# A change to a kernel

A Trainium2 kernel in raw Bass. Each change is traced through the code before it is run; then its result is given, and at the end why.

## The inputs

From the reference program:

~~~python
kernel_name = 'mk_lm_tower_d1_tok_ids768_r4_bb73b2'
~~~

The reference program's inputs, by name, type and shape:

~~~text
x: int32 [64, 128]
L0_tok_emb: float32 [50257, 192]
L0_attn_W_qkv: float32 [192, 4608]
L0_attn_b_qkv: float32 [4608]
L0_attn_W_proj: float32 [1536, 192]
L0_attn_b_proj: float32 [192]
L0_ffn_switch_w: float32 [192, 8]
L0_ffn_switch_b: float32 [8]
L0_ffn_w1: float32 [8, 192, 768]
L0_ffn_b1: float32 [8, 768]
L0_ffn_w2: float32 [8, 768, 192]
L0_ffn_b2: float32 [8, 192]
~~~

## The kernel

This version passes the check below. Parts that the changes do not touch are left out, as marked.

~~~python
from contextlib import ExitStack
import concourse.bass as bass
from concourse import mybir
ALU = mybir.AluOpType
ACT = mybir.ActivationFunctionType
AX = mybir.AxisListType
F32 = mybir.dt.float32
F16 = mybir.dt.float16
BF16 = mybir.dt.bfloat16
I32 = mybir.dt.int32
I16 = mybir.dt.int16
U16 = mybir.dt.uint16
U8 = mybir.dt.uint8
P = 128
B, T = 64, 128
N = B * T
D = 192
HEADS = 8
HD = HEADS * D
DH = D // 2
DT = D // 3
TQ = HD // P
GT = T // HEADS
G = N // GT
TG = G // P
CG = P // GT
UNIT = 2
CU = P // UNIT
CHUNKS = (G + 1 + CG - 1) // CG
E = 8
F = 768
FC = F // P
CAP = int(1.25 * N / E)
HALF = GT // 2
MS = 4
MU = MS * CG
FILLS = 8
EPS = 1e-5
RB = 8
NB = B // RB
NOWHERE = 65536.0
PAD = 65535
NCOL = 28
TILE = 32
SLOTS = 12 * TILE
SPARE = 3
GID, RANKZ, KIND = GT, GT + 1, GT + 2
FROM = GT + 4
BIG = FROM + GT
BYTES = BIG + 2
PAY = BYTES + 2 * T
def build(nc, x, emb, w_qkv, b_qkv, w_proj, b_proj, sw, sb_, w1, b1, w2, b2, out):
    ctx = ExitStack()
    with ctx:
        def sb(name, shape, dt=F32):
            return ctx.enter_context(nc.sbuf_tensor(name, shape, dt))
        def sem(name):
            return ctx.enter_context(nc.semaphore(name))
        bx_d = nc.dram_tensor("bx_d", (CHUNKS * P, 2 * D + 1), F32, kind="Internal").ap()
# ... lines 60 to 62 left out
        AREA = 2 * 3 * HD
# ... lines 64 to 67 left out
        XT_R = 11 * HD // 2
# ... lines 69 to 77 left out
        WORK = 8192
# ... lines 79 to 95 left out
        reset_g = sb("reset_g", [P, TG, GT])
        c128 = sb("c128", [P, 1])
        lag_off = sb("lag_off", [P, NB])
        gid_h = sb("gid_h", [P, TG], F16)
        row_i = sb("row_i", [P, 8], I32)
        pcol = sb("pcol", [P, 1])
        halfm = sb("halfm", [P, 1])
        cst = sb("cst", [P, 8])
        m16 = sb("m16", [P, CHUNKS + 1])
        flags = sb("flags", [P, CHUNKS + 1])
        iota_q8 = sb("iota_q8", [MU, 2])
        slot_of = sb("slot_of", [MU, 2])
        unit_of = sb("unit_of", [MU, HEADS, GT], BF16)
        unit_of_k = sb("unit_of_k", [MU, GT, HEADS], BF16)
        units = sb("units", [MU, HEADS, GT], BF16)
        others = sb("others", [MU, MS, P], BF16)
        sides = sb("sides", [MU, 2, P], BF16)
        nbq = sb("nbq", [MU, 2], BF16)
        q8r = sb("q8r", [MU, 1])
        warm = sb("warm", [1, 1])
        minus_half = sb("minus_half", [P, 1])
        x_u = sb("x_u", [P, T], U16)
        x_pad = sb("x_pad", [P, 2 * T], U16)
        nk = sb("nk", [P, B], I32)
        lagm = sb("lagm", [P, B], I32)
        m4 = sb("m4", [P, TG, GT])
        pos4 = sb("pos4", [P, TG, GT])
        cum = sb("cum", [P, TG, GT])
        plc = sb("plc", [P, TG, GT])
        cls = sb("cls", [P, 3, TG], F16)
        clf = sb("clf", [P, TG])
# ... lines 127 to 145 left out
        mult = sb("mult", [P, 1])
# ... lines 147 to 162 left out
        xft = sb("xft", [DH + 1, 2, P])
        st = sb("st", [P, 12])
        st2 = sb("st2", [P, 12])
        rt = sb("rt", [P, 40])
# ... lines 167 to 187 left out
        banks = [ctx.enter_context(nc.psum_tensor(f"bank{i}", [P, 512], F32)) for i in range(8)]
# ... lines 189 to 217 left out
        SCANS = ((0, 4), (4, 6), (6, 7), (7, 8))
        used = [0]
        def cut(base, n):
            a = used[0]
            used[0] += n
            assert used[0] <= base.shape[1]
            return base[:, a:a + n]
# ... lines 225 to 239 left out
        VP = used[0]
# ... lines 241 to 290 left out
        s_order = sem("s_order")
        s_mask = sem("s_mask")
# ... lines 293 to 309 left out
        s_sides = sem("s_sides")
        s_var = sem("s_var")
# ... lines 312 to 383 left out
        def _(sp):
# ... lines 385 to 415 left out
            for i in range(FILLS):
                rows = N // FILLS
                sp.dma_start(out_rows[i * rows:(i + 1) * rows, :].rearrange("(p r) d -> p r d", p=P),
                             bz.rearrange("p (r d) -> p r d", r=1).to_broadcast([P, rows // P, D])).then_inc(s_fill_out, 16)
            sp.wait_ge(s_fill_out, 16 * FILLS)
            sp.sem_inc(s_filled, CHUNKS)
# ... lines 422 to 424 left out
                sp.wait_ge(s_yo_mm, j * 4 + 4)
                sp.sem_inc(s_sp_steps, 1)
                sp.dma_start(bx[:, 0:2 * D + 1], bx_d[bass.ds(j * P, P), :]).then_inc(s_cur_in, 16)
            sp.wait_ge(s_cur_in, n * 16 + 16)
            sp.sem_inc(s_sp_steps, 1)
            sp.wait_ge(s_fill_out, 16 * FILLS)
            sp.nop()
        @block.gpsimd
        def _(pool):
            def iota(out_, pattern, base, mult_):
                return pool.iota(out_, pattern, base=base, channel_multiplier=mult_, allow_small_or_imprecise_dtypes=True)
            iota(row_i[:, 0:1], [[0, 1]], 0, 1)
            pool.memset(c128[:, :], 128.0)
            pool.memset(slot_i[:, :], int(NOWHERE))
            pool.drain().then_inc(s_rows_set, 1)
            iota(unit_of[:, :, :], [[0, HEADS], [1, GT // UNIT], [0, UNIT]], 0, 0)
            iota(unit_of_k[:, :, :], [[1, GT // UNIT], [0, UNIT * HEADS]], 0, 0)
            iota(others[:, :, :], [[1, MS], [0, P]], 0, 0)
            iota(iota_q8[:, :], [[MU, 2]], 0, 1)
            iota(lag_off[:, :], [[2 * RB, NB]], -2 * RB * (NB - 1), 0)
            pool.drain().then_inc(s_mask, 1)
            iota(ibase[0:B, :], [[1, B]], 1, 0)
            iota(ibase[B:2 * B, :], [[1, B]], 1 + B, 0)
            pool.drain()
            pool.memset(reset_g[:, :, :], 1.0)
            pool.memset(ones_h[:, :], 1.0)
            pool.memset(ident_h[:, :], 0.0)
            pool.memset(ident[:, :], 0.0)
            pool.memset(ones[:, :], 1.0)
            pool.drain()
            pool.affine_select(out=ident[:, :], in_=ident[:, :], compare_op=ALU.not_equal, fill=1.0, base=0,
                               pattern=[[-1, P]], channel_multiplier=1)
            pool.memset(reset_g[:, :, 0:1], 0.0)
            pool.affine_select(out=ident_h[:, :], in_=ident_h[:, :], compare_op=ALU.not_equal, fill=1.0, base=0,
                               pattern=[[-1, P]], channel_multiplier=1)
            pool.drain()
            for h in range(2):
                pool.affine_select(out=before_h[B * h:B * (h + 1), :].rearrange("p (h b) -> p h b", h=2),
                                   in_=ones_h[B * h:B * (h + 1), :].rearrange("p (h b) -> p h b", h=2),
                                   compare_op=ALU.is_gt, fill=0.0, base=-h, pattern=[[1, 2], [2, B]], channel_multiplier=-2)
                iota(gid_h[B * h:B * (h + 1), :], [[1, TG]], 1 + TG * h, 2 * TG)
            pool.drain()
            pool.drain().then_inc(s_order, 1)
            pool.tensor_copy(pay[:, :, GID], gid_h[:, :])
            pool.memset(lead_h[:, :], 0.0)
            pool.memset(pay[:, :, KIND + 1], 0.0)
            pool.memset(pay[:, :, BIG + 1], 0.0)
            iota(iota_ru[:, :], [[1, CU], [0, UNIT]], 1, 0)
            iota(iota_rb[:, :], [[CG, CG], [0, GT]], 1, 0)
            iota(iota_1h[:, :], [[1, P]], 1, 0)
            iota(iota_c[:, :, :], [[0, 2], [1, T]], 1, 0)
            iota(iota_f[:, :], [[1, P]], 0, 0)
            iota(iota_s[:, :], [[1, SLOTS]], 0, 0)
            iota(pcol3[:, :], [[P, 3]], 0, 1)
            iota(limits[:, :, :], [[0, E], [TILE, SPARE]], TILE, 0)
            pool.memset(ends[:, :, :], 0.0)
            pool.memset(spill[:, 0, :], float(E - 1))
            pool.drain()
            pool.memset(ends[:, :, SPARE - 1:SPARE], 1.0)
            pool.memset(bx[:, D:D + 1], 1.0)
            pool.affine_select(out=lower_h[:, :], in_=ones_h[:, :], compare_op=ALU.is_gt, fill=0.0, base=0,
                               pattern=[[1, P]], channel_multiplier=-1)
            iota(pcol[:, :], [[0, 1]], 0, 1)
            pool.affine_select(out=lead_h[:, :].rearrange("p (h u) -> p h u", h=2), in_=lead_h[:, :].rearrange("p (h u) -> p h u", h=2),
                               compare_op=ALU.not_equal, fill=1.0, base=0, pattern=[[0, 2], [-UNIT, CU]], channel_multiplier=1)
            pool.memset(m16[:, :], 0.0)
            pool.memset(flags[:, :], 0.0)
            pool.memset(zero0[:, :], 0.0)
            pool.memset(cz[:, :], 0.0)
            pool.drain()
            pool.memset(halfm[0:CU, :], -2.0)
            pool.memset(halfm[CU:P, :], -1.0)
            pool.drain()
            pool.memset(minus_half[:, :], -0.5)
            pool.memset(first[:, :], 0.0)
            pool.drain()
            pool.memset(xft[DH:DH + 1, 0, :], 1.0)
            pool.drain()
            pool.memset(m16[0:1, 0:1], float(GT))
            pool.memset(flags[:, 0:1], 1.0)
            pool.memset(first[0:1, :], 1.0)
            pool.drain().then_inc(s_consts, 1)
            def deviation(s, count):
                pool.wait_ge(s_var, count)
                pool.sem_inc(s_pool_steps, 1)
                pool.tensor_tensor(s[:, 8:9], s[:, 9:10], minus_half[:, :], ALU.pow).then_inc(s_dev, 1)
            pool.wait_ge(s_counts, 1)
            n = pool.value_load(counts_i[0:1, 0:1], min_val=1, max_val=CHUNKS)
            with pool.Fori(0, n) as c:
                pool.wait_ge(s_id, c + 1)
                pool.sem_inc(s_pool_steps, 1)
                pool.indirect_dma_start(emb_t[:, :], None, emb, bass.IndirectOffsetOnAxis(ap=idi[:, 0:1], axis=0)).then_inc(s_moved, 16)
                pool.memset(q_row, -1.0).then_inc(s_q_row, 1)
                pool.drain()
                deviation(st, c * 2 + 1)
                deviation(st2, c * 2 + 2)
            def chunk_out(i):
                pool.indirect_dma_start(out_parts, bass.IndirectOffsetOnAxis(ap=slot_i[:, i:i + 1], axis=0), yo[:, 4 * i * D:4 * (i + 1) * D], None,
                                        bounds_check=4 * G - 1, oob_is_err=False).then_inc(s_moved, 16)
# ... lines 524 to 562 left out
        def _(se):
# ... lines 564 to 567 left out
            se.dma_start(wsw_s[DH:DH + 1, 0, :], sb_.rearrange("(o n) -> o n", o=1)).then_inc(s_small_in, 16)
            se.dma_start(wproj_s[:, :, :], w_proj.rearrange("(t p) d -> p t d", p=P)).then_inc(s_wproj_in, 16)
            se.dma_start(w1_s[0:DH, 0, :, :], w1[:, 0:DH, :].rearrange("e p f -> p e f")).then_inc(s_w1_in, 16)
            x_bytes = x_i.bitcast(U8).rearrange("p (t k) -> p t k", k=4)
            se.wait_ge(s_x_in, 32)
            for t in range(TG):
                se.activation(pay[:, t, BYTES:BYTES + T], x_bytes[:, :, 1], ACT.Copy, scale=256.0)
                last = se.copy(pay[:, t, BYTES + T:PAY], x_bytes[:, :, 0])
            last.then_inc(s_bytes, 1)
            se.wait_ge(s_bqk_mm, 1)
            se.activation(bqk[:, 0, :], ps_bqk[:, 0:TQ], ACT.Copy, scale=-1.0)
            se.copy(bqk[:, 1, :], ps_bqk[:, TQ:2 * TQ]).then_inc(s_bqk, 1)
            for i in range(4):
                se.wait_ge(s_bv_mm, i + 1)
                se.copy(bv_s[:, 384 * i:384 * (i + 1)], mm[i][:, 0:384]).then_inc(s_bv, 1)
            se.wait_ge(s_mask, 1)
            for i in range(3):
                se.wait_ge(s_scan, i + 1)
                for k in range(*SCANS[i]):
                    part = run[:, offs[k]:offs[k + 1]]
                    se.activation(part, part, ACT.Identity, bias=lag_off[:, k:k + 1]).then_inc(s_lag_off, 1)
            se.wait_ge(s_counts, 1)
            n = se.value_load(counts_i[0:1, 0:1], min_val=1, max_val=CHUNKS)
            with se.Fori(0, n) as c:
                se.wait_ge(s_rows_mm, c + 1)
                se.copy(rowp[:, :], ps_from).then_inc(s_rowp, 1)
                se.wait_ge(s_mult, c + 1)
                se.activation(lnm[:, 2:3], lnm[:, 0:1], ACT.Ln).then_inc(s_ln, 1)
                se.wait_ge(s_lnrow_mm, c + 1)
                se.copy(lnrow[DT:DT + 1, :], ps_lnrow).then_inc(s_lnrow, 1)
                se.drain()
                se.copy(k_row, lnrow[DT:DT + 1, :].rearrange("p (g r j) -> p g r j", g=CG, j=1).to_broadcast([1, CG, GT, HEADS]))
                for w, (dst, sign) in enumerate(((q_lo, -1.0), (k_lo, 1.0))):
                    se.wait_ge(s_tile_mm, c * 16 + 5 + w)
# ... lines 602 to 615 left out
                def exponentials(p):
                    se.wait_ge(s_max, c * 4 + p + 1)
                    for g in (2 * p, 2 * p + 1):
                        last = se.activation(ex[:, g, :], s_bank[p][:, P * (g % 2):P * (g % 2 + 1)], ACT.Exp, bias=sm[:, 1, g:g + 1],
                                             scale=-1.0, accum_out=sm[:, 2, g:g + 1])
                    last.then_inc(s_exp, 1)
                def turned_p(p):
                    se.wait_ge(s_pt_mm, c * 4 + p + 1)
                    se.activation(pt[:, 2 * p:2 * p + 2, :].rearrange("p g a -> p (g a)"), pt_bank[p][:, 0:2 * P], ACT.Copy, scale=float(D) ** -0.5).then_inc(s_pt, 1)
                def summed(g0, g1, bank, count):
                    se.wait_ge(s_tile_mm, c * 16 + count)
                    out_of = bank[:, 0:P * (g1 - g0)].rearrange("p (g m e r) -> p e g m r", g=g1 - g0, e=2, r=GT)
                    se.copy(ot_by[:, 0, g0:g1], out_of[:, 0])
                    se.copy(ot_by[DT:P, 1, g0:g1], out_of[0:DT, 1]).then_inc(s_act_tiles, 1)
# ... lines 630 to 645 left out
            def spare_first(t):
                e = se.value_load(extra_i[0:1, t:t + 1], min_val=0, max_val=E - 1)
                return se.copy(w1_x[:, t, :, :], w1_s[:, :, bass.ds(e, 1), :].rearrange("p h e f -> p h (e f)"))
            def gelu(j, g):
                for i in range(2):
                    se.wait_ge(s_h_mm, j * 6 + 2 * g + i + 1)
                    se.activation(hg[:, g % 2, 384 * i:384 * (i + 1)], mm[2 * (g % 2) + i][:, 0:384], ACT.Gelu).then_inc(s_hg, 1)
            def hidden_turned(j, g, parts):
                for i in range(parts):
                    se.wait_ge(s_ht_mm, j * 6 + 2 * g + i + 1)
                    se.copy(ht[:, 3 * i:3 * i + 3, :].rearrange("p f s -> p (f s)"), ps_s[i][:, 0:384]).then_inc(s_ht_act, 1)
            def out_stored(j, g):
                se.wait_ge(s_o_mm, j * 3 + g + 1)
                se.copy(o_sb[:, g, :], ps_o).then_inc(s_o_act, 1)
            se.wait_ge(s_w1_in, 64)
            with se.Fori(0, n) as j:
# ... lines 662 to 678 left out
                az_row = az[:, :].rearrange("p (r d) -> p r d", r=1)
                se.copy(zt[:, 0:8, :], az_row.to_broadcast([P, 8, D]))
                out_stored(j, 2)
                se.copy(zt[:, 8:GT, :], az_row.to_broadcast([P, GT - 8, D])).then_inc(s_zt, 1)
                se.wait_ge(s_moved, n * 16 + j * 32 + 32)
                for i in range(2):
# ... lines 685 to 688 left out
        def _(pe):
            def over(a, m_, k_):
                return a.rearrange("p (a b) -> p a b", b=1).to_broadcast([P, m_, k_])
            pe.wait_ge(s_order, 1)
            pe.wait_ge(s_bqkv_in, 32)
            pe.transpose(ps_bqk, bqk_in[:, :], ident[0:2 * TQ, 0:2 * TQ]).then_inc(s_bqk_mm, 1)
# ... lines 695 to 698 left out
            for t in range(TG):
                pe.matmul(rank, before_h[:, :], cls[:, :, t:t + 1].to_broadcast([P, 3, TG]), start=t == 0, stop=False)
            for t in range(TG - 1):
                pe.matmul(rank[:, :, t + 1:TG], ident_h[:, :], cls[:, :, t:t + 1].to_broadcast([P, 3, TG - 1 - t]), start=False, stop=t == TG - 2)
            for t in range(TG):
                last = pe.matmul(ps_s[0][:, 0:3], ones_h[:, :], cls[:, :, t], start=t == 0, stop=t == TG - 1)
            last.then_inc(s_rank_mm, 1)
            def turn_rows(src_, a, b):
                pe.transpose(a[0:DH, :], src_[:, 0:DH], ident[:, :])
                return pe.transpose(b[0:DH, :], src_[:, DH:D], ident[:, :])
            def run_idle(k, bank=mm[3]):
                for i in range(k):
                    pe.matmul(bank[:, :], ones_h[:, :], pay[:, :, :].rearrange("p t k -> p (t k)")[:, 0:512], start=True, stop=True)
# ... lines 712 to 714 left out
            pe.wait_ge(s_bv, 4)
            pe.wait_ge(s_counts, 1)
            n = pe.value_load(counts_i[0:1, 0:1], min_val=1, max_val=CHUNKS)
            with pe.Fori(0, n) as c:
                for t in range(TG):
                    pe.wait_ge(s_pick, c * TG + t + 1)
                    pe.matmul(ps_from, pick[:, t, :], pay[:, t, 0:FROM], start=t == 0, stop=t == TG - 1)
                    last = pe.matmul(ps_row, pick[:, t, :], pay[:, t, FROM:PAY], start=t == 0, stop=t == TG - 1)
                last.then_inc(s_rows_mm, 1)
                pe.wait_ge(s_pick_z, c + 1)
                for t in range(TG):
                    pe.matmul(ps_zl, pick_z[:, t, :], gid_h[:, t:t + 1], start=t == 0, stop=t == TG - 1)
                for t in range(TG):
                    last = pe.matmul(ps_zrow, gid_h[:, t:t + 1].to_broadcast([P, GT]), pick_z[:, t, :], start=t == 0, stop=t == TG - 1)
                last.then_inc(s_zl_mm, 1)
                run_idle(3)
                pe.wait_ge(s_lnm, c + 1)
                pe.matmul(ps_lnrow, lnm[:, 3:4], ident[:, :], start=True, stop=True).then_inc(s_lnrow_mm, 1)
                run_idle(6)
                pe.wait_ge(s_moved, c * 16 + 16)
                run_idle(4)
                pe.wait_ge(s_wqkv_in, 64)
                pe.wait_ge(s_lnrow, c + 1)
                pe.wait_ge(s_xn, c + 1)
                for h in range(2):
                    for t in range(3):
                        last = pe.matmul(ps_xt[DT * h:DT * (h + 1), P * t:P * (t + 1)], xn[:, DT * t:DT * (t + 1)], spread[:, :], start=True, stop=True)
                last.then_inc(s_xt_mm, 1)
                pe.wait_ge(s_xt, c * 2 + 1)
                lower, upper = slice(0, DT), slice(DT, P)
                for i in range(2):
                    vs = slice(384 * i, 384 * (i + 1))
                    for t in range(3):
                        a_ = pe.matmul(mm[i][:, 0:384], xt_r[lower, t, :], wv_s[lower, t, vs], start=t == 0, stop=t == 2)
# ... lines 749 to 765 left out
                def bars(p):
                    pe.matmul(s_bank[p][:, 0:2 * P], sides[:, p // 2, :], others[:, 2 * (p % 2):2 * (p % 2) + 2, :].rearrange("p s n -> p (s n)"),
                              start=True, stop=False, skip_group_check=True)
                def scores(p):
                    for h, (q_, k_) in enumerate(((q_hi, at_k[:, 0:HEADS * P]), (q_lo_1, at_k[0:DT + 1, HEADS * P:2 * HEADS * P]))):
                        for g in (2 * p, 2 * p + 1):
                            last = pe.matmul(s_bank[p][:, P * (g % 2):P * (g % 2 + 1)], q_[:, g, :, :].rearrange("p j r -> p (j r)"),
                                             k_[:, P * g:P * (g + 1)], start=False, stop=h == 1, skip_group_check=True)
                    last.then_inc(s_s_mm, 1)
                def turn_p(p):
                    pe.wait_ge(s_p, c * 4 + p + 1)
                    for a in range(2):
                        last = pe.transpose(pt_bank[p][:, P * a:P * (a + 1)], ex[:, 2 * p + a, :], ident[:, :])
                    last.then_inc(s_pt_mm, 1)
                def weighted(p):
                    pe.wait_ge(s_pt, c * 4 + p + 2)
                    for half in range(2):
                        for a in range(2):
                            o = P * (a + (2 if p == 1 else 0))
                            last = pe.matmul(pv_bank[p][half][:, o:o + P], vp[:, 2 * p + a, DT * half:DT * half + P], pt[:, 2 * p + a, :], start=True, stop=True)
                        if p > 0:
                            last.then_inc(s_tile_mm, 1)
                pe.wait_ge(s_sides, c + 1)
                bars(0)
                bars(1)
# ... lines 791 to 817 left out
                last.then_inc(s_y_mm, 1)
                run_idle(11)
                pe.wait_ge(s_xf, c + 1)
                turn_rows(xf, ps_x, ps_x2).then_inc(s_xft_mm, 1)
                pe.wait_ge(s_xft, c + 1)
                pe.matmul(ps_l, xft[:, 0, :], wsw_s[:, 0, :], start=True, stop=False)
                pe.matmul(ps_l, xft[0:DH, 1, :], wsw_s[0:DH, 1, :], start=False, stop=True).then_inc(s_l_mm, 1)
                run_idle(5)
                pe.wait_ge(s_route, c + 1)
                pe.matmul(ps_cum, lower_h[:, :], onehot[:, :], start=True, stop=True)
                pe.matmul(ps_cnt, ones_h[:, :], onehot[:, :], start=True, stop=True).then_inc(s_cnt_mm, 1)
                pe.wait_ge(s_bx, c + 1)
                pe.matmul(ps_z0, first[:, :], bx[:, :], start=True, stop=True).then_inc(s_z0_mm, 1)
                run_idle(8)
            pe.wait_ge(s_w1_in, 64)
            pe.wait_ge(s_w2_in, 16 * (FC + 1))
            def first_of(g, t, h, i):
                k_ = DH + h
                fs = slice(384 * i, 384 * (i + 1))
                return w1_s[0:k_, h, 4 * g + t, fs] if g < 2 else w1_x[0:k_, t, h, fs]
            def second_of(g, t, f):
                return w2_s[:, f, 4 * g + t, :] if g < 2 else w2_x[:, t, f, :]
            def tiles(g):
                return 4 if g < 2 else SPARE
            def hidden(g):
                for i in range(2):
                    bank = mm[2 * (g % 2) + i]
                    for h in range(2):
                        for t in range(tiles(g)):
                            a = P * g + TILE * t
                            last = pe.matmul(bank[TILE * t:TILE * (t + 1), 0:384], xs[0:DH + h, h, a:a + TILE], first_of(g, t, h, i),
                                             start=h == 0, stop=h == 1)
                    last.then_inc(s_h_mm, 1)
            def turn_hidden(j, g):
                for i in range(2):
                    pe.wait_ge(s_hg, j * 6 + 2 * g + i + 1)
                    for f in range(3):
                        last = pe.transpose(ps_s[i][:, P * f:P * (f + 1)], hg[:, g % 2, P * (3 * i + f):P * (3 * i + f + 1)], ident[:, :])
                    last.then_inc(s_ht_mm, 1)
            def expert_out(g):
                for f in range(FC):
                    for t in range(tiles(g)):
                        last = pe.matmul(ps_o[TILE * t:TILE * (t + 1), :], ht[:, f, TILE * t:TILE * (t + 1)], second_of(g, t, f),
                                         start=f == 0, stop=f == FC - 1)
                last.then_inc(s_o_mm, 1)
            def rows_out(i, lhs, rhs, opened):
                for a in range(2):
                    r = 2 * i + a
                    last = pe.matmul(mm[i][:, D * a:D * (a + 1)], lhs[:, 2 * r:2 * r + 2, :].rearrange("p h u -> p (h u)"), rhs,
                                     start=not opened and a == 0, stop=opened, skip_group_check=True)
                return last
            with pe.Fori(0, n) as j:
# ... lines 870 to 876 left out
                for i, k in enumerate((0, 1, 2, 24)):
                    last = pe.transpose(ps_t[:, P * i:P * (i + 1)], cur[:, k:k + 1].to_broadcast([P, P]), ident[:, :])
                last.then_inc(s_turn_mm, 1)
                pe.wait_ge(s_xs_act, j + 1)
# ... lines 881 to 905 left out
                pe.wait_ge(s_o_act, j * 3 + 2)
                pe.matmul(ps_c0, turned_e[:, 0:1].to_broadcast([E, P]), b2_s[:, :], start=True, stop=False)
                pe.matmul(ps_c0, back[:, 0, 0:1].to_broadcast([P, P]), o_sb[:, 0, :], start=False, stop=False)
                pe.matmul(ps_c0, back[:, 1, 0:1].to_broadcast([P, P]), o_sb[:, 1, :], start=False, stop=True).then_inc(s_acc3_mm, 1)
                for i in range(2):
                    rows_out(i, sel_b, bm, False)
# ... lines 912 to 927 left out
        def _(dve):
            def then(ins):
                dve.drain()
            def over(a, dims):
                return a.to_broadcast([P] + dims)
            dve.memset(x_pad[:, :], PAD)
            dve.wait_ge(s_rows_set, 1)
            r0 = row_i[:, 0:1]
            dve.tensor_scalar(row_i[:, 1:2], r0, 1, None, ALU.bitwise_and)
            dve.tensor_scalar(row_i[:, 2:3], r0, GT - 1, None, ALU.bitwise_and)
            dve.tensor_scalar(row_i[:, 3:4], r0, 1, None, ALU.arith_shift_right)
            dve.tensor_scalar(row_i[:, 4:5], r0, 4, None, ALU.arith_shift_right)
            dve.tensor_scalar(row_i[:, 5:6], r0, CG - 1, None, ALU.bitwise_and)
            then(dve.tensor_scalar(row_i[:, 6:7], r0, 3, None, ALU.arith_shift_right))
            dve.tensor_copy(slot_of[:, :], row_i[0:MU, 5:7])
            then(dve.tensor_copy(cst[:, 0:5], row_i[:, 0:5]))
            c1, c2, us0, us1, inner = (cst[:, k:k + 1] for k in (5, 6, 3, 7, 4))
            dve.tensor_scalar(c1, cst[:, 1:2], 1.0, None, ALU.add)
            dve.tensor_tensor(c2, cst[:, 2:3], cst[:, 1:2], ALU.subtract)
            then(dve.scalar_tensor_tensor(out=us1, in0=cst[:, 4:5], scalar=float(CG), in1=us0, op0=ALU.mult, op1=ALU.subtract))
            then(dve.tensor_scalar(inner, cst[:, 2:3], 0.0, -1.0, ALU.is_gt, ALU.mult))
            dve.wait_ge(s_mask, 1)
            dve.tensor_scalar(units[:, :, :], unit_of[:, :, :], slot_of[:, 0:1], None, ALU.is_equal)
            dve.tensor_scalar(unit_of_k[:, :, :], unit_of_k[:, :, :], slot_of[:, 0:1], None, ALU.not_equal)
            then(dve.tensor_scalar(others[:, :, :], others[:, :, :], slot_of[:, 1:2], 1e30, ALU.is_equal, ALU.mult))
            dve.tensor_tensor(others[:, :, :], others[:, :, :],
                              unit_of_k[:, :, :].rearrange("p (o k) j -> p o (k j)", o=1).to_broadcast([MU, MS, P]), ALU.mult)
            dve.wait_ge(s_x_in, 32)
            dve.tensor_copy(x_u[:, :], x_i)
            dve.tensor_copy(x_pad[0:B, T - 1:2 * T - 1], x_i[0:B, :])
            then(dve.tensor_copy(x_pad[B:2 * B, T:2 * T], x_i[B:2 * B, :]))
            def blk(t, k):
                return t[:, offs[k]:offs[k + 1]].rearrange("p (r i) -> p r i", r=RB)
            for k in range(NB):
                shifted = bass.AP(x_pad, 2 * RB * k + starts[k], [[2 * T, P], [2, RB], [1, lens[k]]])
                dve.tensor_tensor(blk(eq, k), over(x_u[:, starts[k]:T].rearrange("p (o i) -> p o i", o=1), [RB, lens[k]]),
                                  shifted, ALU.is_equal)
            dve.drain()
            for k0, k1_ in SCANS:
                part = slice(offs[k0], offs[k1_])
                dve.tensor_tensor_scan(run[:, part], over(c128[:, :], [offs[k1_] - offs[k0]]), eq[:, part], 0.0, ALU.add, ALU.mult).then_inc(s_scan, 1)
            dve.drain()
            step = 1
            while step < NB:
                for k in range(step - 1, NB - 1, 2 * step):
                    if step == 1:
                        dve.wait_ge(s_lag_off, min(k + 2, NB - 1))
                    to = blk(run, k + step)[:, :, 16 * step:lens[k + step]]
                    dve.tensor_tensor(to, blk(run, k), to, ALU.max)
                dve.drain()
                step *= 2
            rows = blk(run, NB - 1)
            for w in (4, 2, 1):
                a, b_ = RB - 2 * w, RB - w
                then(dve.scalar_tensor_tensor(out=rows[:, b_:b_ + w, :], in0=rows[:, a:a + w, :], scalar=-2.0 * w, in1=rows[:, b_:b_ + w, :],
                                              op0=ALU.add, op1=ALU.max))
# ... lines 984 to 989 left out
            flat = m4[:, :, :].rearrange("p t r -> p (t r)")
            dve.wait_ge(s_order, 1)
            then(dve.tensor_scalar(flat, nk[:, :], 0.0, None, ALU.is_lt))
            then(dve.tensor_tensor_scan(cum[:, :, :].rearrange("p t r -> p (t r)"), reset_g[:, :, :].rearrange("p t r -> p (t r)"), flat, 0.0, ALU.mult, ALU.add))
            cnt = cum[:, :, GT - 1]
            dve.tensor_scalar(cls[:, 0, :], cnt, 1.0, None, ALU.is_equal)
            dve.tensor_scalar(cls[:, 1, :], cnt, float(UNIT), float(CG), ALU.is_ge, ALU.mult)
            dve.tensor_scalar(cls[:, 2, :], cnt, 0.0, None, ALU.is_equal).then_inc(s_cls, 1)
            dve.tensor_scalar(clf[:, :], cnt, float(UNIT), None, ALU.is_ge)
            dve.tensor_scalar(pay[:, :, KIND:BIG + 1:BIG - KIND], cnt.rearrange("p (t o) -> p t o", o=1).to_broadcast([P, TG, 2]), float(UNIT), None, ALU.is_ge)
            dve.tensor_scalar(lagm[:, :], nk[:, :], T - 1, None, ALU.bitwise_and)
            cnt_r = over(cnt.rearrange("p (t o) -> p t o", o=1), [TG, GT])
# ... lines 1002 to 1009 left out
            def first_kind():
                for t in range(TG):
                    dve.tensor_scalar(pick[:, t, :], iota_ru[:, :], ab[:, t:t + 1], None, ALU.is_equal)
            def second_kind(t):
                return dve.scalar_tensor_tensor(out=pick[:, t, :], in0=iota_rb[:, :], scalar=ab[:, TG + t:TG + t + 1], in1=pick[:, t, :],
                                                op0=ALU.is_equal, op1=ALU.add)
            def third_kind():
                dve.tensor_copy(q8r[:, :], ab[0:MU, 2 * TG:2 * TG + 1])
                dve.drain()
                dve.tensor_scalar(ab[:, :], ab[:, :], -float(CU), None, ALU.add)
                for t in range(TG):
                    last = dve.tensor_scalar(pick_z[:, t, :], iota_1h[:, :], zr[:, t:t + 1], None, ALU.is_equal)
                last.then_inc(s_pick_z, 1)
            dve.wait_ge(s_consts, 1)
            dve.scalar_tensor_tensor(out=ab[:, 0:TG], in0=rank[:, 0, :], scalar=float(UNIT), in1=cls[:, 0, :], op0=ALU.add, op1=ALU.mult)
            then(dve.tensor_scalar(tot_i[:, 0:1], tot[:, 0:1], float(CG), None, ALU.add))
            dve.tensor_copy(pay[:, :, RANKZ], rank[:, 2, :])
# ... lines 1027 to 1041 left out
            def norm(dst, src_, s, count):
                then(dve.bn_stats(s[:, 0:6], src_))
                then(dve.bn_aggr(s[:, 6:8], s[:, 0:6]))
                dve.tensor_scalar(s[:, 9:10], s[:, 7:8], EPS, None, ALU.add).then_inc(s_var, 1)
                dve.wait_ge(s_dev, count)
                return dve.tensor_scalar(dst, src_, s[:, 6:7], s[:, 8:9], ALU.subtract, ALU.mult)
            def turned(dst):
                return dve.tensor_copy(dst[0:DH, :, :], ps_m[0:DH, D:D + 2 * P].rearrange("p (h t) -> p h t", h=2))
            lower, upper = slice(0, DT), slice(DT, P)
            def biased(dst, src_, b_, w):
                k_, heads = src_.shape[0], b_.shape[1]
                return dve.tensor_tensor(dst.rearrange("p g j r -> p j g r"), b_.rearrange("p (j o u) -> p j o u", o=1, u=1).to_broadcast([k_, heads, CG, GT]),
                                         src_.rearrange("p (j g r) -> p j g r", j=heads, g=CG), ALU.add if w else ALU.subtract)
            dve.wait_ge(s_bqk, 1)
            with dve.Fori(0, n) as c:
                dve.wait_ge(s_rows_mm, c + 1)
                then(dve.scalar_tensor_tensor(out=place[:, :], in0=ps_row[:, GT:GT + 1], scalar=c2, in1=c1, op0=ALU.mult, op1=ALU.add))
                dve.wait_ge(s_rowp, c + 1)
                then(dve.scalar_tensor_tensor(out=zpos[:, :], in0=ps_row[:, 0:GT], scalar=place[:, :], in1=rowp[:, 0:GT], op0=ALU.is_equal, op1=ALU.mult,
                                              accum_out=pos[:, :]))
                then(dve.scalar_tensor_tensor(out=zid[:, :], in0=iota_c[:, :, :].rearrange("p a i -> p (a i)"), scalar=pos[:, :], in1=ps_row[:, BYTES - FROM:PAY - FROM],
                                              op0=ALU.is_equal, op1=ALU.mult, accum_out=idf[:, :]))
                dve.tensor_copy(idi[:, :], idf[:, :]).then_inc(s_id, 1)
                third_kind()
                zrow = cur[:, 8:8 + GT]
                then(dve.tensor_scalar(zrow, ps_row[:, 0:GT], place[:, :], None, ALU.is_equal))
                dve.tensor_scalar(match[:, :], pos[:, :], 0.0, None, ALU.is_gt)
                then(dve.tensor_reduce(cur[:, 3:4], zrow, AX.X, ALU.add))
                then(dve.tensor_scalar(mult[:, :], cur[:, 3:4], m16[:, bass.ds(c, 1)], None, ALU.add))
                dve.tensor_scalar(lnm[:, 0:1], mult[:, :], 1.0, None, ALU.max).then_inc(s_mult, 1)
                dve.tensor_scalar(lnm[:, 1:2], mult[:, :], 0.5, -1e30, ALU.is_lt, ALU.mult)
                then(dve.tensor_scalar(nbq[:, :], iota_q8[:, :], q8r[:, :], None, ALU.is_lt))
                dve.wait_ge(s_ln, c + 1)
                dve.tensor_tensor(lnm[:, 3:4], lnm[:, 1:2], lnm[:, 2:3], ALU.add).then_inc(s_lnm, 1)
                dve.tensor_tensor(sides[:, :, :], units[:, :, :].rearrange("p (o j) k -> p o (j k)", o=1).to_broadcast([MU, 2, P]),
                                  nbq[:, :].rearrange("p (q o) -> p q o", o=1).to_broadcast([MU, 2, P]), ALU.mult).then_inc(s_sides, 1)
                dve.tensor_copy(cur[:, 2:3], rowp[:, GID:GID + 1])
                dve.tensor_copy(cur[:, 4:5], rowp[:, RANKZ:RANKZ + 1])
                dve.scalar_tensor_tensor(out=cur[:, 5:6], in0=rowp[:, KIND:KIND + 1], scalar=us1, in1=us0, op0=ALU.mult, op1=ALU.add)
                then(dve.tensor_scalar(cur[:, 6:7], rowp[:, KIND:KIND + 1], inner, 1.0, ALU.mult, ALU.add))
                dve.tensor_copy(cur[:, 7:8], flags[:, bass.ds(c, 1)])
                dve.tensor_scalar(ident_m[:, :], ident[:, :], match[:, :], None, ALU.mult)
                dve.tensor_tensor(cur[:, 6:7], cur[:, 6:7], rowp[:, GID:GID + 1], ALU.mult)
                dve.wait_ge(s_zl_mm, c + 1)
                dve.tensor_copy(zl[:, :], ps_zl)
                dve.tensor_copy(zl_row[:, :], ps_zrow)
                dve.wait_ge(s_moved, c * 16 + 16)
                then(dve.bn_stats(st[:, 0:6], emb_t[:, :]))
                then(dve.bn_aggr(st[:, 6:8], st[:, 0:6]))
                then(dve.tensor_scalar(st[:, 9:10], st[:, 7:8], EPS, None, ALU.add))
                dve.sem_inc(s_var, 1)
                dve.tensor_scalar(xn[:, :], emb_t[:, :], st[:, 6:7], None, ALU.subtract)
                dve.wait_ge(s_dev, c * 2 + 1)
                dve.tensor_scalar(spread[:, :], ident_m[:, :], st[:, 8:9], None, ALU.mult).then_inc(s_xn, 1)
                dve.tensor_scalar(h_cur[:, :], emb_t[:, :], match[:, :], None, ALU.mult)
                dve.wait_ge(s_xt_mm, c + 1)
                dve.tensor_copy(xt_r.rearrange("p t (r g) -> p t g r", g=CG), ps_xt.rearrange("p (t g r) -> p t g r", t=3, g=CG)).then_inc(s_xt, 1)
                dve.tensor_copy(xt[:, :, :].rearrange("p t a -> p (t a)"), ps_xt).then_inc(s_xt, 1)
                dve.wait_ge(s_bv, 4)
                dve.wait_ge(s_v_moved, c * 128 + 128)
                for k, i in enumerate((0, 2, 1, 3)):
                    dve.wait_ge(s_tile_mm, c * 16 + k + 1)
                    vs = slice(384 * i, 384 * (i + 1))
                    dve.tensor_tensor(vn[:, vs], mm[i][:, 0:384], bv_s[:, vs], ALU.add).then_inc(s_dve_tiles, 1)
                for w, dst in enumerate((q_hi, k_hi)):
                    dve.wait_ge(s_tile_mm, c * 16 + 5 + w)
                    biased(dst[lower, :, 0:HEADS:2, :], mm[2 * w][upper, :], bqk[upper, w, 0:TQ:3], w).then_inc(s_dve_tiles, 1)
                dve.wait_ge(s_tile_mm, c * 16 + 7)
                biased(q_hi[upper, :, 0:HEADS:2, :], mm[1][lower, :], bqk[lower, 0, 1:TQ:3], 0)
                biased(q_lo[:, :, 1:HEADS:2, :], mm[1][upper, :], bqk[upper, 0, 1:TQ:3], 0).then_inc(s_dve_tiles, 1)
                dve.wait_ge(s_tile_mm, c * 16 + 8)
                biased(k_hi[upper, :, 0:HEADS:2, :], mm[3][lower, :], bqk[lower, 1, 1:TQ:3], 1).then_inc(s_dve_tiles, 1)
                dve.wait_ge(s_tile_mm, c * 16 + 9)
                biased(q_hi[:, :, 1:HEADS:2, :], mm[0][:, :], bqk[:, 0, 2:TQ:3], 0).then_inc(s_dve_tiles, 1)
                dve.wait_ge(s_tile_mm, c * 16 + 10)
                biased(k_hi[:, :, HEADS - 1:HEADS, :], ps_m[:, 0:P], bqk[:, 1, TQ - 1:TQ], 1).then_inc(s_dve_tiles, 1)
                def smallest(p):
                    dve.wait_ge(s_s_mm, c * 4 + p + 1)
                    dve.tensor_reduce(sm[:, 1, 2 * p:2 * p + 2], s_bank[p][:, 0:2 * P].rearrange("p (g l) -> p g l", g=2), AX.X, ALU.min).then_inc(s_max, 1)
                def scaled(p):
                    gs = slice(2 * p, 2 * p + 2)
                    dve.wait_ge(s_exp, c * 4 + p + 1)
                    then(dve.reciprocal(sm[:, 3, gs], sm[:, 2, gs]))
                    dve.tensor_tensor(ex[:, gs, :], ex[:, gs, :], over(sm[:, 3, gs].rearrange("p (g o) -> p g o", o=1), [2, P]), ALU.mult).then_inc(s_p, 1)
                def summed(g0, g1, bank, count):
                    dve.wait_ge(s_tile_mm, c * 16 + count)
                    out_of = bank[:, 0:P * (g1 - g0)].rearrange("p (g m e r) -> p e g m r", g=g1 - g0, e=2, r=GT)
                    dve.tensor_copy(ot_by[:, 2, g0:g1], out_of[:, 1])
                    dve.tensor_copy(ot_by[lower, 1, g0:g1], out_of[upper, 0]).then_inc(s_dve_tiles, 1)
# ... lines 1131 to 1153 left out
                dve.tensor_scalar(rt[:, 1:2], rt[:, 0:1], -1.0, None, ALU.mult)
                dve.tensor_scalar(rt[:, 24:32], ps_l, rt[:, 0:1], float(E), ALU.is_lt, ALU.mult).then_inc(s_lmax, 1)
                dve.drain()
                then(dve.tensor_tensor(rt[:, 24:32], rt[:, 24:32], iota_f[:, 0:E], ALU.add))
                then(dve.tensor_reduce(cur[:, 1:2], rt[:, 24:32], AX.X, ALU.min))
                dve.tensor_scalar(onehot[:, :], iota_f[:, 0:E], cur[:, 1:2], None, ALU.is_equal).then_inc(s_route, 1)
                dve.tensor_copy(bx_r, cur[:, 1:2])
                dve.wait_ge(s_lexp, c + 1)
# ... lines 1162 to 1166 left out
                dve.wait_ge(s_cnt_mm, c + 1)
                then(dve.tensor_tensor(over_t[:, :, :], ps_cnt.rearrange("p (e t) -> p e t", t=1).to_broadcast([P, E, SPARE]), limits[:, :, :], ALU.is_gt))
                dve.tensor_tensor_scan(spill[:, 1:E + 1, :].rearrange(flat_t), over_t[:, :, :].rearrange(flat_t), ends[:, :, :].rearrange(flat_t),
                                       float(E - 1), ALU.add, ALU.subtract)
# ... lines 1171 to 1175 left out
                then(dve.scalar_tensor_tensor(out=cur[:, 24:25], in0=step, scalar=float(TILE), in1=near, op0=ALU.mult, op1=ALU.add))
                dve.tensor_scalar(perm[:, :], iota_s[:, :], cur[:, 24:25], None, ALU.is_equal).then_inc(s_perm, 1)
                then(dve.tensor_tensor(spill8[:, :], spill[:, 1:E + 1, SPARE - 1], iota_f[:, 0:E], ALU.add))
                for t in range(SPARE):
                    then(dve.scalar_tensor_tensor(out=over_t[:, :, 0], in0=spill8[:, :], scalar=E - 2 + t + 0.5, in1=ones[:, 0:E], op0=ALU.is_lt, op1=ALU.mult,
                                                  accum_out=cur[:, 25 + t:26 + t]))
                dve.tensor_copy(cols[:, bass.ds(c + 1, 1), :].rearrange("p o k -> p (o k)"), cur[:, :])
# ... lines 1183 to 1191 left out
            def paired(a):
                return a.rearrange("p (r h) -> p h r", h=2)
            def halves(a):
                return a.rearrange("p (h r) -> p h r", h=2)
            with dve.Fori(0, n) as j:
# ... lines 1197 to 1204 left out
                dve.wait_ge(s_turn_mm, j + 1)
                dve.tensor_scalar(turned_e, rb[0:E, :], pcol[0:E, :], None, ALU.is_equal).then_inc(s_onehot, 1)
                for g in range(3):
                    last = dve.tensor_scalar(back[:, g, :], sb_t, pcol3[:, g:g + 1], None, ALU.is_equal)
# ... lines 1209 to 1218 left out
                then(dve.scalar_tensor_tensor(out=tmp_a, in0=pb, scalar=prob, in1=tmp_a, op0=ALU.is_equal, op1=ALU.mult))
                dve.scalar_tensor_tensor(out=tied, in0=rb, scalar=route, in1=tmp_a, op0=ALU.is_equal, op1=ALU.mult).then_inc(s_ahead, 1)
                same, over_p, tie_p, more = (sc[:, k:k + 1] for k in range(4))
                dve.tensor_scalar(same, e0, route, None, ALU.is_equal)
# ... lines 1223 to 1248 left out
                dve.scalar_tensor_tensor(out=sel_b, in0=units_b, scalar=us, in1=over(z_out.rearrange("p (s o) -> p s o", o=1), [GT, CU]),
                                         op0=ALU.is_equal, op1=ALU.mult).then_inc(s_sel_b, 1)
                dve.drain()
                dve.scalar_tensor_tensor(out=sel_k, in0=units_b, scalar=us, in1=over(kept.rearrange("p (s o) -> p s o", o=1), [GT, CU]),
                                         op0=ALU.is_equal, op1=ALU.mult).then_inc(s_sel_k, 1)
                dve.drain()
                dve.wait_ge(s_tot_mm, j + 1)
# ... lines 1256 to 1291 left out
                then(dve.tensor_copy(cur[:, :], cols[:, bass.ds(j + 1, 1), :].rearrange("p o k -> p (o k)")))
                dve.tensor_scalar(perm[:, :], iota_s[:, :], cur[:, 24:25], None, ALU.is_equal).then_inc(s_perm, 1)
                dve.sem_inc(s_cur, 1)
            dve.nop()
_INS = ["x", "L0_tok_emb", "L0_attn_W_qkv", "L0_attn_b_qkv", "L0_attn_W_proj", "L0_attn_b_proj",
        "L0_ffn_switch_w", "L0_ffn_switch_b", "L0_ffn_w1", "L0_ffn_b1", "L0_ffn_w2", "L0_ffn_b2"]
def kernel(**inputs):
# ... lines 1299 to 1303 left out
    for name in _INS:
        a = _np.ascontiguousarray(inputs[name])
        arrays[f"in_{name}"] = a
        args.append(nc.dram_tensor(f"in_{name}", a.shape, mybir.dt.from_np(a.dtype), kind="ExternalInput").ap())
    args.append(nc.dram_tensor("out_0", (B, T, D), F32, kind="ExternalOutput").ap())
# ... lines 1309 to 1312 left out
~~~

## The check

Each version is built for the chip and then run in the instruction-level simulator with its race detector on. The run must end, and the outputs must be finite and agree with the reference within bounds. A version can fail by a data race, a semaphore race, a deadlock, NaN or inf, wrong values, a read of memory that it has not written, or a refusal by the build. The simulator fills memory that was never written with NaN and refuses most reads of bytes that still belong to an earlier tile. The race detector takes semaphore waits and drains, with what follows from them, as order. Queue order serves between TensorE's matmuls and transposes, except in the row-tile case below; on another engine it does not order a compute instruction's write after an earlier compute instruction's read, whatever the distance. It also counts as data races, when nothing orders them, two engines on one PSUM bank and 32-partition quadrant, reads included; two matmuls from different row tiles of one tiling mode into one bank and quadrant; and two Pool instructions in which different Q7 cores both read or both write the same 16 partitions, the cores being counted from each operand's start partition. A wait on an engine's compute instruction covers its earlier compute instructions. Most reads of SBUF or PSUM bytes last written under another tensor's name are refused, padding included.

## Change 1, to the kernel above

~~~diff
--- before.py
+++ after.py
@@ -108,6 +108,8 @@
         unit_of = sb("unit_of", [MU, HEADS, GT], BF16)
         unit_of_k = sb("unit_of_k", [MU, GT, HEADS], BF16)
         units = sb("units", [MU, HEADS, GT], BF16)
+        apart = sb("apart", [MU, GT, HEADS], BF16)
+        slots_4 = sb("slots_4", [MU, MS, P], BF16)
         others = sb("others", [MU, MS, P], BF16)
         sides = sb("sides", [MU, 2, P], BF16)
         nbq = sb("nbq", [MU, 2], BF16)
@@ -437,12 +439,6 @@
             pool.memset(c128[:, :], 128.0)
             pool.memset(slot_i[:, :], int(NOWHERE))
             pool.drain().then_inc(s_rows_set, 1)
-            iota(unit_of[:, :, :], [[0, HEADS], [1, GT // UNIT], [0, UNIT]], 0, 0)
-            iota(unit_of_k[:, :, :], [[1, GT // UNIT], [0, UNIT * HEADS]], 0, 0)
-            iota(others[:, :, :], [[1, MS], [0, P]], 0, 0)
-            iota(iota_q8[:, :], [[MU, 2]], 0, 1)
-            iota(lag_off[:, :], [[2 * RB, NB]], -2 * RB * (NB - 1), 0)
-            pool.drain().then_inc(s_mask, 1)
             iota(ibase[0:B, :], [[1, B]], 1, 0)
             iota(ibase[B:2 * B, :], [[1, B]], 1 + B, 0)
             pool.drain()
@@ -464,6 +460,7 @@
                                    compare_op=ALU.is_gt, fill=0.0, base=-h, pattern=[[1, 2], [2, B]], channel_multiplier=-2)
                 iota(gid_h[B * h:B * (h + 1), :], [[1, TG]], 1 + TG * h, 2 * TG)
             pool.drain()
+            iota(lag_off[:, :], [[2 * RB, NB]], -2 * RB * (NB - 1), 0)
             pool.drain().then_inc(s_order, 1)
             pool.tensor_copy(pay[:, :, GID], gid_h[:, :])
             pool.memset(lead_h[:, :], 0.0)
@@ -504,6 +501,11 @@
             pool.memset(flags[:, 0:1], 1.0)
             pool.memset(first[0:1, :], 1.0)
             pool.drain().then_inc(s_consts, 1)
+            iota(unit_of[:, :, :], [[0, HEADS], [1, GT // UNIT], [0, UNIT]], 0, 0)
+            iota(unit_of_k[:, :, :], [[1, GT // UNIT], [0, UNIT * HEADS]], 0, 0)
+            iota(slots_4[:, :, :], [[1, MS], [0, P]], 0, 0)
+            iota(iota_q8[:, :], [[MU, 2]], 0, 1)
+            pool.drain().then_inc(s_mask, 1)
             def deviation(s, count):
                 pool.wait_ge(s_var, count)
                 pool.sem_inc(s_pool_steps, 1)
@@ -580,7 +582,7 @@
             for i in range(4):
                 se.wait_ge(s_bv_mm, i + 1)
                 se.copy(bv_s[:, 384 * i:384 * (i + 1)], mm[i][:, 0:384]).then_inc(s_bv, 1)
-            se.wait_ge(s_mask, 1)
+            se.wait_ge(s_order, 1)
             for i in range(3):
                 se.wait_ge(s_scan, i + 1)
                 for k in range(*SCANS[i]):
@@ -727,10 +729,10 @@
                 for t in range(TG):
                     last = pe.matmul(ps_zrow, gid_h[:, t:t + 1].to_broadcast([P, GT]), pick_z[:, t, :], start=t == 0, stop=t == TG - 1)
                 last.then_inc(s_zl_mm, 1)
-                run_idle(3)
+                run_idle(2)
                 pe.wait_ge(s_lnm, c + 1)
                 pe.matmul(ps_lnrow, lnm[:, 3:4], ident[:, :], start=True, stop=True).then_inc(s_lnrow_mm, 1)
-                run_idle(6)
+                run_idle(5)
                 pe.wait_ge(s_moved, c * 16 + 16)
                 run_idle(4)
                 pe.wait_ge(s_wqkv_in, 64)
@@ -946,12 +948,6 @@
             dve.tensor_tensor(c2, cst[:, 2:3], cst[:, 1:2], ALU.subtract)
             then(dve.scalar_tensor_tensor(out=us1, in0=cst[:, 4:5], scalar=float(CG), in1=us0, op0=ALU.mult, op1=ALU.subtract))
             then(dve.tensor_scalar(inner, cst[:, 2:3], 0.0, -1.0, ALU.is_gt, ALU.mult))
-            dve.wait_ge(s_mask, 1)
-            dve.tensor_scalar(units[:, :, :], unit_of[:, :, :], slot_of[:, 0:1], None, ALU.is_equal)
-            dve.tensor_scalar(unit_of_k[:, :, :], unit_of_k[:, :, :], slot_of[:, 0:1], None, ALU.not_equal)
-            then(dve.tensor_scalar(others[:, :, :], others[:, :, :], slot_of[:, 1:2], 1e30, ALU.is_equal, ALU.mult))
-            dve.tensor_tensor(others[:, :, :], others[:, :, :],
-                              unit_of_k[:, :, :].rearrange("p (o k) j -> p o (k j)", o=1).to_broadcast([MU, MS, P]), ALU.mult)
             dve.wait_ge(s_x_in, 32)
             dve.tensor_copy(x_u[:, :], x_i)
             dve.tensor_copy(x_pad[0:B, T - 1:2 * T - 1], x_i[0:B, :])
@@ -1070,11 +1066,9 @@
                 then(dve.tensor_scalar(mult[:, :], cur[:, 3:4], m16[:, bass.ds(c, 1)], None, ALU.add))
                 dve.tensor_scalar(lnm[:, 0:1], mult[:, :], 1.0, None, ALU.max).then_inc(s_mult, 1)
                 dve.tensor_scalar(lnm[:, 1:2], mult[:, :], 0.5, -1e30, ALU.is_lt, ALU.mult)
-                then(dve.tensor_scalar(nbq[:, :], iota_q8[:, :], q8r[:, :], None, ALU.is_lt))
+                dve.drain()
                 dve.wait_ge(s_ln, c + 1)
                 dve.tensor_tensor(lnm[:, 3:4], lnm[:, 1:2], lnm[:, 2:3], ALU.add).then_inc(s_lnm, 1)
-                dve.tensor_tensor(sides[:, :, :], units[:, :, :].rearrange("p (o j) k -> p o (j k)", o=1).to_broadcast([MU, 2, P]),
-                                  nbq[:, :].rearrange("p (q o) -> p q o", o=1).to_broadcast([MU, 2, P]), ALU.mult).then_inc(s_sides, 1)
                 dve.tensor_copy(cur[:, 2:3], rowp[:, GID:GID + 1])
                 dve.tensor_copy(cur[:, 4:5], rowp[:, RANKZ:RANKZ + 1])
                 dve.scalar_tensor_tensor(out=cur[:, 5:6], in0=rowp[:, KIND:KIND + 1], scalar=us1, in1=us0, op0=ALU.mult, op1=ALU.add)
@@ -1088,8 +1082,7 @@
                 dve.wait_ge(s_moved, c * 16 + 16)
                 then(dve.bn_stats(st[:, 0:6], emb_t[:, :]))
                 then(dve.bn_aggr(st[:, 6:8], st[:, 0:6]))
-                then(dve.tensor_scalar(st[:, 9:10], st[:, 7:8], EPS, None, ALU.add))
-                dve.sem_inc(s_var, 1)
+                dve.tensor_scalar(st[:, 9:10], st[:, 7:8], EPS, None, ALU.add).then_inc(s_var, 1)
                 dve.tensor_scalar(xn[:, :], emb_t[:, :], st[:, 6:7], None, ALU.subtract)
                 dve.wait_ge(s_dev, c * 2 + 1)
                 dve.tensor_scalar(spread[:, :], ident_m[:, :], st[:, 8:9], None, ALU.mult).then_inc(s_xn, 1)
@@ -1097,6 +1090,15 @@
                 dve.wait_ge(s_xt_mm, c + 1)
                 dve.tensor_copy(xt_r.rearrange("p t (r g) -> p t g r", g=CG), ps_xt.rearrange("p (t g r) -> p t g r", t=3, g=CG)).then_inc(s_xt, 1)
                 dve.tensor_copy(xt[:, :, :].rearrange("p t a -> p (t a)"), ps_xt).then_inc(s_xt, 1)
+                dve.wait_ge(s_mask, 1)
+                dve.tensor_scalar(nbq[:, :], iota_q8[:, :], q8r[:, :], None, ALU.is_lt)
+                dve.tensor_scalar(units[:, :, :], unit_of[:, :, :], slot_of[:, 0:1], None, ALU.is_equal)
+                dve.tensor_scalar(apart[:, :, :], unit_of_k[:, :, :], slot_of[:, 0:1], None, ALU.not_equal)
+                then(dve.tensor_scalar(others[:, :, :], slots_4[:, :, :], slot_of[:, 1:2], 1e30, ALU.is_equal, ALU.mult))
+                dve.tensor_tensor(others[:, :, :], others[:, :, :],
+                                  apart[:, :, :].rearrange("p (o k) j -> p o (k j)", o=1).to_broadcast([MU, MS, P]), ALU.mult)
+                dve.tensor_tensor(sides[:, :, :], units[:, :, :].rearrange("p (o j) k -> p o (j k)", o=1).to_broadcast([MU, 2, P]),
+                                  nbq[:, :].rearrange("p (q o) -> p q o", o=1).to_broadcast([MU, 2, P]), ALU.mult).then_inc(s_sides, 1)
                 dve.wait_ge(s_bv, 4)
                 dve.wait_ge(s_v_moved, c * 128 + 128)
                 for k, i in enumerate((0, 2, 1, 3)):
~~~

### Trace

1. The hunks, in order.
- Two new SBUF tensors: `apart` [MU, GT, HEADS] BF16 and `slots_4` [MU, MS, P] BF16.
- Pool: five early iotas and `pool.drain().then_inc(s_mask, 1)` go. `lag_off` moves to just before the `s_order` drain. The other four move after the `s_consts` drain, with `others` replaced by `slots_4`, and end in the `s_mask` drain.
- ScalarE: the wait before the lag biases becomes `se.wait_ge(s_order, 1)`.
- TensorE: `run_idle(3)` becomes 2 and `run_idle(6)` becomes 5, on bank `mm[3]`.
- VectorE setup: the `s_mask` wait and the writes of `units`, `unit_of_k` and `others` go.
- VectorE loop: the `nbq` line becomes a bare drain, and the `sides` line leaves its place. The drain and `sem_inc(s_var, 1)` become `.then_inc(s_var, 1)` on the writer of `st[:, 9:10]`. After the `xt` copies comes a new block building `nbq`, `units`, `apart`, `others` and `sides`.

2. Sizes. GT = 128/8 = 16, CG = 8, MU = 32. `apart` takes 16*8*2 = 256 B and `slots_4` takes 4*128*2 = 1024 B per partition, 1280 B more. The total cannot be formed, since many tensor declarations are left out. Growth is small, and nothing printed shows a limit being met.

3. `lag_off`: does ScalarE read it only after it is written? The writer is `iota(lag_off[:, :], [[2 * RB, NB]], ...)`, followed at once by `pool.drain().then_inc(s_order, 1)`. The drain comes after the iota, so the increment follows its completion. ScalarE now waits for exactly that semaphore before `bias=lag_off[:, k:k + 1]`. The pattern and all eight columns are unchanged. The preceding `pool.drain()` separates it from the `gid_h` iota, and the buffers differ in any case.

4. Can the new ScalarE wait close a cycle? Pool's printed path to `s_order` holds only memsets, iotas, selects and drains, and no wait. VectorE reaches `tensor_tensor_scan(...).then_inc(s_scan, 1)` after `s_rows_set` and `s_x_in`, and its own `wait_ge(s_order, 1)` stands later, after the max steps that need `s_lag_off`. ScalarE therefore gets `s_order`, then `s_scan`, and serves `s_lag_off`. `s_order` receives one increment, so adding a reader creates no ambiguous wait.

5. The late Pool iotas. They write `unit_of`, `unit_of_k`, `slots_4` and `iota_q8`, four separate names on partitions 0 to 31. No two share bytes, so the Q7 cores have nothing to conflict over. The Trainium skill's GPSIMD page warns that consecutive Pool instructions are no barrier between cores; here none reads another's output, and the drain precedes the `s_mask` increment. Patterns fill 8*8*2 = 128, 8*16 = 128, 4*128 = 512 and 2 elements, as the shapes require. This point comes before `pool.wait_ge(s_counts, 1)`, so no VectorE progress is needed to reach it.

6. Removed setup block on VectorE: which waits and drains went with it? `slot_of` is written before `then(dve.tensor_copy(cst[:, 0:5], ...))`, so it is drained long before the loop. `cst` columns end in their own `then`. The `x_pad` memset precedes several of the remaining drains, so the later copies into `x_pad` are ordered after it. `c128`, read by the scan, is covered by `s_rows_set`: its memset precedes that drain. The `s_mask` wait covered nothing else VectorE reads before `s_order`.

7. The `lnm` chain after the `nbq` move. Columns 0 and 1 are written, then `dve.drain()` stands, then `s_ln` is awaited, then column 3 reads columns 1 and 2. Column 1 is drained and column 2 is ScalarE's, covered by `s_ln`. The old drain survives under another form.

8. `s_var`: does Pool read `st[:, 9:10]` too early? The increment is now attached to the writing instruction; the skill's PSUM page says engine-attached updates fire on completion. Pool's `deviation` waits for count 1 at c = 0, 3 at c = 1, and 2n-1 on the last trip. The even counts come from `norm` on `st2`, which waits on `s_dev` afterwards. Counts keep their values and have one producer engine.

9. The lost drain after `st[:, 9:10]`: does anything nearby need it? `xn` reads `st[:, 6:7]`, drained by `then(dve.bn_aggr(...))`. `spread` reads `ident_m`, written before the bn_stats drain, and `st[:, 8:9]`, covered by `s_dev`. `h_cur` reads `emb_t` and `match`, both ordered earlier. At c + 1 the rewrite of column 9 follows VectorE's wait on `s_dev` from trip c, so Pool's read is over. Pool's rewrite of column 8 follows the next `s_var`, before which VectorE has drained after its read. That removal is safe.

10. The new loop block on the first trip. `s_mask` covers the four Pool sources. `q8r` is written in `third_kind()` and followed by a drain. `nbq`, `units`, `apart` and the first `others` write have disjoint outputs and drained inputs. The `then` on `others` drains all four. The in-place `others` multiply reads drained `others` and `apart`; `sides` reads drained `units` and `nbq`. Every operand starts at partition 0, so the two-input instructions have one quadrant. The destination BF16 dtypes are those of the old code.

11. Does TensorE see finished `others`? `bars(p)` reads `sides` and `others` after `pe.wait_ge(s_sides, c + 1)`. The increment is on `sides`, behind the `others` multiply on the same engine, and such a wait covers earlier instructions. Nothing printed reads these two earlier in the trip.

12. Middle and last trips: can VectorE rewrite `others` while TensorE still reads it? VectorE in trip c passes `dve.wait_ge(s_cnt_mm, c + 1)`, whose increment is on a matmul behind all four `bars` and `scores`. The rewrite in c + 1 follows, so the read is over. Could repeated execution spoil the masks? `others` restarts from `slots_4` and `unit_of_k` is no longer overwritten, as `apart` takes the comparison. Each trip rebuilds 1e30 times the same 0/1 mask. VectorE's own earlier reads of `units`, `nbq` and `apart` lie behind many drains, for example those around `bn_stats` in the next trip.

13. Loop deadlock: `sides` is now after `s_xt_mm`. TensorE produces `s_xt_mm` after `s_lnm`, `s_moved`, `s_lnrow` and `s_xn`, none of which needs `s_sides`; `s_lnm` is still incremented before. TensorE's printed `s_sides` wait stands after the `xt` work. Lines 749 to 765 are left out, but the VectorE block waits only for `s_mask`, already independent of TensorE.

14. `run_idle`: the fewer matmuls write scratch in `mm[3]` with `start=True, stop=True`. No printed reader uses those values, no semaphore is attached, and no order rests on their duration. The real `mm[3]` tiles come later.

15. Weighing. No unordered access, changed count or unwritten read was found. The riskiest new access is the per-trip rewrite of `others` against TensorE's `bars`, closed by `dve.wait_ge(s_cnt_mm, c + 1)`; its forward direction is closed by `s_sides`. Residual doubt lies in left-out readers of the moved constants and in the SBUF total. The forecast is a pass.

Verdict before the run: it passes the check (chance of passing: 88 in 100).

### Result

The version passed the check. It also gave the right result on a Trainium2 chip.

## Why change 1 passed

A near version failed with a data race:

~~~text
RaceCondition: Serialization hazard (Pool instruction with Q7 core 0 writing SBUF partitions 64-79 then Pool instruction with Q7 core 4 writing SBUF partitions 64-79): the earlier instruction is Pool instruction #22 and engine Pool is only synchronized with Pool instructions through #18 when the current instruction issues; two Q7 cores both reading, or both writing, the same 16 SBUF partitions at the same time can corrupt data and hang the Pool engine (seen on trn2 hardware). Make the Pool engine wait for the earlier instruction's completion before it issues the current one.
Earlier instruction:
[cut]
~~~

From that version to this one:

~~~diff
--- before.py
+++ after.py
@@ -460,6 +460,6 @@
                                    compare_op=ALU.is_gt, fill=0.0, base=-h, pattern=[[1, 2], [2, B]], channel_multiplier=-2)
                 iota(gid_h[B * h:B * (h + 1), :], [[1, TG]], 1 + TG * h, 2 * TG)
+            pool.drain()
             iota(lag_off[:, :], [[2 * RB, NB]], -2 * RB * (NB - 1), 0)
-            pool.drain()
             pool.drain().then_inc(s_order, 1)
             pool.tensor_copy(pay[:, :, GID], gid_h[:, :])
~~~

The place most easily broken is the moved iota on Pool. The loop's last instruction writes `gid_h[B * h:B * (h + 1), :]` with h = 1, an operand starting at partition 64. Cores are counted from that start, so core 0 writes partitions 64 to 79. Next, `iota(lag_off[:, :], ...)` starts at partition 0 and covers all 128, so core 4 writes partitions 64 to 79. The buffers differ, but the rule in the message concerns two Q7 cores both writing the same 16 partitions.

What keeps it right is the `pool.drain()` standing between the loop and the iota. The near version had its drains only after the iota. Its message reports core 0 then core 4 on partitions 64-79, with Pool synchronized through #18 and the earlier instruction #22. Four instructions stand in the loop, so #22 is likely the h = 1 `gid_h` iota; the instruction text is cut. The GPSIMD page agrees that consecutive Pool instructions are no barrier between cores. Before the change, `lag_off` was written ahead of the `ibase` iotas, with the `s_mask` drain and further drains between it and the loop, so the pair was ordered.

The four late iotas all start at partition 0, so each 16-partition group keeps one core.

The trace in hindsight. Step 3 decided it, by naming the `pool.drain()` before `lag_off`. Its added reason, "the buffers differ in any case", is false as protection: the near version had the same two buffers and raced. Step 5 is false in "No two share bytes, so the Q7 cores have nothing to conflict over": all four operands use partitions 0 to 31, and they are safe because all start at 0, so core 0 owns 0 to 15 and core 1 owns 16 to 31 in each. Step 15 named the `others` rewrite as riskiest and passed over this place. Steps 8 and 12 lean partly on left-out lines for the `norm` call and the later `bars`. The pass settles, for the simulator, the doubts about left-out readers and SBUF space; the separate chip run gave the right result.

To carry over. When a Pool instruction is moved next to one whose operand starts at another partition, work out which core handles each 16-partition group from each operand's start, and where different cores both read or both write one group, find the wait or explicit drain between them; separate buffers do not remove this hazard.
